# A change to a kernel

A Trainium2 kernel in Tile for eight cores. Each change is traced through the code before it is run; then its result is given, and at the end why.

## The reference

~~~python
import numpy as np
import jax
import jax.numpy as jnp
def _softmax(x, axis=-1):
    return jax.nn.softmax(x, axis=axis)
def _gelu(x):
    return jax.nn.gelu(x, approximate=True)
def _silu(x):
    return jax.nn.silu(x)
def _sigmoid(x):
    return jax.nn.sigmoid(x)
def _layernorm(x, axis=-1, eps=1e-5):
    m = jnp.mean(x, axis=axis, keepdims=True)
    v = jnp.var(x, axis=axis, keepdims=True)
    return (x - m) / jnp.sqrt(v + eps)
def _scatter_add(tgt, idx, src, axis=0):
    return tgt.at[idx].add(src)
def _segment_sum(src, seg, n):
    return jax.ops.segment_sum(src, seg, n)
kernel_name = 'mk_adj_preln_d2_adj_128_77babb'
def setup_float32(seed: int = 0):
    np.random.seed(seed)
    _w = jnp.asarray
    def _rec_inputs():
        import jax
        import jax.numpy as jnp
        _gk = jax.random.key(0)
        x = 7.22e-05 + 1 * jax.random.normal(jax.random.fold_in(_gk, 1), (8, 2048, 128), jnp.float32)
        _a = jax.random.bernoulli(jax.random.fold_in(_gk, 2), 0.0078125, (2048, 2048))
        _a = jnp.logical_or(_a, jnp.swapaxes(_a, -1, -2))
        _a = jnp.logical_or(_a, jnp.eye(2048, dtype=bool))
        _af = _a.astype(jnp.float32)
        _af = _af * jax.random.uniform(jax.random.fold_in(_gk, 3), (2048, 2048), jnp.float32, 0.05, 0.000976562)
        adj = _af
        return x, adj
    x, adj = _rec_inputs()
    def _L0_gnn_setup():
        import jax, jax.numpy as jnp
        import numpy as np
        B, N, F_IN, F_OUT, ORDERS = (32, 2048, 128, 128, 2)
        NUM_MATRICES = 2 * ORDERS + 1
        def _cheb_hops(x0, A, orders):
            hops = []
            x1 = jnp.einsum('bnf,nw->bwf', x0, A)
            hops.append(x1)
            xk_1, xk_2 = (x1, x0)
            for _ in range(2, orders + 1):
                x2 = 2.0 * jnp.einsum('bnf,nw->bwf', xk_1, A) - xk_2
                hops.append(x2)
                xk_1, xk_2 = (x2, xk_1)
            return hops
        key = jax.random.key(0)
        k1, k2, k3, k4, k5 = jax.random.split(key, 5)
        X = jax.random.normal(k1, (B, N, F_IN), dtype=jnp.float32)
        A1 = jax.random.uniform(k2, (N, N), dtype=jnp.float32) * (2.0 / N)
        A2 = jax.random.uniform(k3, (N, N), dtype=jnp.float32) * (2.0 / N)
        stdv = 1.0 / np.sqrt(F_OUT)
        Theta1 = jax.random.uniform(k4, (F_IN * NUM_MATRICES, F_OUT), dtype=jnp.float32, minval=-stdv, maxval=stdv)
        bias = jax.random.uniform(k5, (F_OUT,), dtype=jnp.float32, minval=-stdv, maxval=stdv)
        return {'X': X, 'A1': A1, 'A2': A2, 'Theta1': Theta1, 'bias': bias}
    _L0_gnn_all = _L0_gnn_setup()
    _L0_gnn_in = {k: v for k, v in _L0_gnn_all.items() if k in ('Theta1', 'bias', )}
    del _L0_gnn_all
    def _L1_gnn_setup():
        import jax, jax.numpy as jnp
        import numpy as np
        B, N, F_IN, F_OUT = (4, 4096, 128, 128)
        NEG_SLOPE = 0.2
        EDGE_PROB = 0.05
        key = jax.random.key(0)
        kx, ka, kw, ks, kd = jax.random.split(key, 5)
        x = jax.random.normal(kx, (B, N, F_IN), dtype=jnp.float32)
        a = (jax.random.uniform(ka, (N, N)) < EDGE_PROB).astype(jnp.float32)
        a = a.at[jnp.arange(N), jnp.arange(N)].set(1.0)
        bw = float(np.sqrt(6.0 / (F_IN + F_OUT)))
        w = jax.random.uniform(kw, (F_IN, F_OUT), minval=-bw, maxval=bw, dtype=jnp.float32)
        ba = float(np.sqrt(6.0 / (1 + F_OUT)))
        a_src = jax.random.uniform(ks, (F_OUT,), minval=-ba, maxval=ba, dtype=jnp.float32)
        a_dst = jax.random.uniform(kd, (F_OUT,), minval=-ba, maxval=ba, dtype=jnp.float32)
        return {'x': x, 'a': a, 'w': w, 'a_src': a_src, 'a_dst': a_dst}
    _L1_gnn_all = _L1_gnn_setup()
    _L1_gnn_in = {k: v for k, v in _L1_gnn_all.items() if k in ('w', 'a_src', 'a_dst', )}
    del _L1_gnn_all
    return {
        "x": x,
        "adj": adj,
        "L0_gnn_Theta1": _L0_gnn_in["Theta1"],
        "L0_gnn_bias": _L0_gnn_in["bias"],
        "L1_gnn_w": _L1_gnn_in["w"],
        "L1_gnn_a_src": _L1_gnn_in["a_src"],
        "L1_gnn_a_dst": _L1_gnn_in["a_dst"],
    }
def reference_float32(x, adj, L0_gnn_Theta1, L0_gnn_bias, L1_gnn_w, L1_gnn_a_src, L1_gnn_a_dst):
    import jax
    import jax.numpy as jnp
    def _L0_gnn_ref(X, A1, A2, Theta1, bias):
        import jax, jax.numpy as jnp
        import numpy as np
        B, N, F_IN, F_OUT, ORDERS = (32, 2048, 128, 128, 2)
        NUM_MATRICES = 2 * ORDERS + 1
        def _cheb_hops(x0, A, orders):
            hops = []
            x1 = jnp.einsum('bnf,nw->bwf', x0, A)
            hops.append(x1)
            xk_1, xk_2 = (x1, x0)
            for _ in range(2, orders + 1):
                x2 = 2.0 * jnp.einsum('bnf,nw->bwf', xk_1, A) - xk_2
                hops.append(x2)
                xk_1, xk_2 = (x2, xk_1)
            return hops
        xs = [X] + _cheb_hops(X, A1, ORDERS) + _cheb_hops(X, A2, ORDERS)
        x = jnp.stack(xs, axis=2)
        b, n = (X.shape[0], X.shape[1])
        x = x.reshape(b, n, -1)
        out = jax.nn.relu(x @ Theta1 + bias)
        return out
    def _L1_gnn_ref(x, a, w, a_src, a_dst):
        import jax, jax.numpy as jnp
        import numpy as np
        B, N, F_IN, F_OUT = (4, 4096, 128, 128)
        NEG_SLOPE = 0.2
        EDGE_PROB = 0.05
        h = jnp.einsum('bnf,fo->bno', x, w)
        e_src = jnp.einsum('bno,o->bn', h, a_src)
        e_dst = jnp.einsum('bno,o->bn', h, a_dst)
        e = jax.nn.leaky_relu(e_src[:, :, None] + e_dst[:, None, :], negative_slope=NEG_SLOPE)
        mask = (a > 0)[None, :, :]
        e = jnp.where(mask, e, -jnp.inf)
        alpha = jax.nn.softmax(e, axis=-1)
        out = jnp.einsum('bij,bjo->bio', alpha, h)
        return out
    h = jnp.maximum(_layernorm(x, axis=-1), 0.0)
    x = x + _L0_gnn_ref(h, adj, adj, L0_gnn_Theta1, L0_gnn_bias)
    h = jnp.maximum(_layernorm(x, axis=-1), 0.0)
    x = x + _L1_gnn_ref(h, adj, L1_gnn_w, L1_gnn_a_src, L1_gnn_a_dst)
    return x
_drawn_inputs = setup_float32
def setup_float32(seed=0):
    import zlib
    import numpy as np
    out = dict(_drawn_inputs(seed))
    spreads = {}
    factors = {}
    for name, (base, spread) in spreads.items():
        noise = np.random.default_rng([zlib.crc32(name.encode()), seed]).standard_normal(out[name].shape)
        drawn = base * np.exp(spread * noise) if base else spread * noise
        out[name] = jnp.asarray(drawn.astype(out[name].dtype))
    for name, factor in factors.items():
        out[name] = (out[name] * factor).astype(out[name].dtype)
    return out
def setup_inputs():
    return {k: jnp.asarray(v).astype(jnp.bfloat16) for k, v in setup_float32(0).items()}
def reference(**inputs):
    out = reference_float32(**{k: v.astype(jnp.float32) for k, v in inputs.items()})
    return jax.tree.map(lambda v: v.astype(jnp.bfloat16), out)
~~~

## The kernel

This version passes the check below.

~~~python
from concourse import mybir, bass, libnrt
A = mybir.AluOpType
AF = mybir.ActivationFunctionType
BF = mybir.dt.bfloat16
F32 = mybir.dt.float32
E = mybir.EngineType
NB = 16
EPS = 1e-5
def input_shard_spec():
    return {"x": (("core_a", "core_b", "hbm"), None, None)}
def route(arm, dst_rank):
    lg = arm.logical - arm.logical % 8 + dst_rank
    lg %= libnrt.TRN2_NUM_CORES_PER_NODE
    pd = libnrt.logical_to_physical_core_id(lg, arm.node_id_4, trn_type="TRN2")
    ps = arm.pa.phys
    pa = libnrt.PhysicalAddress.from_phys(pd)
    assert pd // 8 == ps // 8
    return pa, libnrt.get_dma_mask_from_physical(ps, pd)
def arrivals(arm, dst_rank):
    n = 0
    base = arm.logical - arm.logical % 8
    pd = libnrt.logical_to_physical_core_id((base + dst_rank) % 128, arm.node_id_4, trn_type="TRN2")
    for r in range(8):
        ps = libnrt.logical_to_physical_core_id((base + r) % 128, arm.node_id_4, trn_type="TRN2")
        n += libnrt.get_dma_mask_from_physical(ps, pd).bit_count()
    return n
def kernel(tc, ins, outs):
    nc = tc.nc
    x, adj = ins["x"], ins["adj"]
    out = outs[0]
    pid = nc.partition_id()
    def rows(ap):
        return ap.rearrange("(c p t) f -> p c t f", c=4, t=4)
    evd = nc.dram_tensor("evd", [4, 8, 128, 512], BF)
    groups = [list(range(8))]
    with tc.sbuf_pool(name="sb", bufs=1) as sb, tc.sbuf_pool(name="wk", bufs=3) as wk, \
            tc.psum_pool(name="pp", bufs=2) as pp:
        xs = sb.tile([128, NB, 128], BF, name="xs")
        a = [sb.tile([128, 2048], BF, name=f"a{k}") for k in range(NB)]
        th = sb.tile([128, 5, 128], BF, name="th")
        wext = sb.tile([128, 129], BF, name="wext")
        bias = sb.tile([128, 128], BF, name="bias")
        nc.vector.memset(bias[:], 0.0)
        zer = sb.tile([128, 512], BF, name="zer")
        nc.vector.memset(zer[:], 0.0)
        one0 = sb.tile([128, 128], BF, name="one0")
        nc.vector.memset(one0[:], 0.0)
        nc.vector.memset(one0[0:1, :], 1.0)
        asd = sb.tile([128, 2, 128], BF, name="asd")
        for c in range(4):
            nc.sync.dma_start(out=xs[:, 4 * c:4 * c + 4, :], in_=rows(x[0])[:, c])
        av = rows(adj)
        for k in range(NB):
            nc.sync.dma_start(out=a[k][:], in_=av[:, k // 4, k % 4])
        nc.sync.dma_start(out=th[:], in_=ins["L0_gnn_Theta1"].rearrange("(m f) o -> f m o", m=5))
        nc.sync.dma_start(out=wext[:, 0:128], in_=ins["L1_gnn_w"][:, :])
        nc.sync.dma_start(out=bias[0:1, :], in_=ins["L0_gnn_bias"].rearrange("(a f) -> a f", a=1))
        nc.sync.dma_start(out=asd[:, 0, :], in_=ins["L1_gnn_a_src"].rearrange("(a f) -> a f", a=1).to_broadcast([128, 128]))
        nc.sync.dma_start(out=asd[:, 1, :], in_=ins["L1_gnn_a_dst"].rearrange("(a f) -> a f", a=1).to_broadcast([128, 128]))
        own = sb.tile([128, 2048], BF, name="own")
        nc.sync.dma_start(out=own[:], in_=adj.rearrange("(s t) w -> s t w", t=4)[bass.ds((pid // 4 + 2) * 128, 128), bass.ds(pid % 4, 1), :]
                          .rearrange("s a w -> s (a w)"))
        idn = sb.tile([128, 128], BF, name="idn")
        nc.gpsimd.memset(idn[:], 0.0)
        nc.gpsimd.affine_select(out=idn[:], in_=idn[:], pattern=[[-1, 128]], compare_op=A.not_equal,
                                fill=1.0, base=0, channel_multiplier=1)
        epst = sb.tile([128, 1], F32, name="epst")
        nc.gpsimd.memset(epst[:], EPS)
        def layernorm(src, dst, nd):
            n = src.shape[1]
            st = wk.tile([128, 4, 6], F32, name="st")
            mv = wk.tile([128, 4, 2], F32, name="mv")
            for t in range(n):
                nc.vector.bn_stats(st[:, t, :], src[:, t, :])
                nc.vector.bn_aggr(mv[:, t, :], st[:, t, :])
            rs = wk.tile([128, 4], F32, name="rs")
            nc.scalar.activation(rs[:, 0:n], mv[:, 0:n, 1], AF.Ln, bias=epst[:])
            nc.scalar.activation(rs[:, 0:n], rs[:, 0:n], AF.Exp, scale=-0.5)
            if nd < n:
                nm = wk.tile([128, 4], F32, name="nm")
                nc.vector.scalar_tensor_tensor(nm[:, nd:n], mv[:, nd:n, 0], -1.0, rs[:, nd:n], A.mult, A.mult)
            if nd:
                tmp = wk.tile([128, 4, 128], BF, name="lnt", bufs=2)
                for t in range(nd):
                    nc.vector.tensor_scalar(tmp[:, t, :], src[:, t, :], mv[:, t, 0:1], rs[:, t:t + 1], A.subtract, A.mult)
                nc.vector.tensor_scalar(dst[:, 0:nd, :], tmp[:, 0:nd, :], 0.0, None, A.max)
            for t in range(nd, n):
                nc.scalar.activation(dst[:, t, :], src[:, t, :], AF.Relu, bias=nm[:, t:t + 1], scale=rs[:, t:t + 1])
        nc.scalar.preload_act_table_set("natural_log_exp_and_others")
        h0 = [sb.tile([128, 4, 128], BF, name=f"h0_{c}") for c in range(4)]
        h0T = [sb.tile([128, 8, 128], BF, name=f"h0T_{c}") for c in range(2)]
        with tc.manual_schedule(engines={mybir.EngineType.Activation}):
            for c in range(4):
                layernorm(xs[:, 4 * c:4 * c + 4, :], h0[c][:], 4 if c == 0 else 2)
        t24 = wk.tile([128, 128], F32, name="t24", bufs=1)
        nc.vector.tensor_tensor(t24[:], th[:, 2, :], th[:, 4, :], A.add)
        thA = sb.tile([128, 128], BF, name="thA")
        nc.vector.tensor_tensor(thA[:], th[:, 0, :], t24[:], A.subtract)
        thB = sb.tile([128, 128], BF, name="thB")
        nc.vector.tensor_tensor(thB[:], th[:, 1, :], th[:, 3, :], A.add)
        thC = sb.tile([128, 128], BF, name="thC")
        nc.vector.tensor_scalar(thC[:], t24[:], 2.0, None, A.mult)
        wa = sb.tile([128, 2], F32, name="wa")
        for q in range(2):
            tmp = wk.tile([128, 128], F32, name="wtmp", bufs=1)
            nc.vector.tensor_tensor(tmp[:], wext[:, 0:128], asd[:, q, :], A.mult)
            nc.vector.reduce_sum(wa[:, q:q + 1], tmp[:], axis=mybir.AxisListType.X)
        nc.vector.tensor_copy(wext[:, 128:129], wa[:, 1:2])
        wsb = sb.tile([128, 128], BF, name="wsb")
        nc.vector.memset(wsb[:], 1.0)
        nc.vector.tensor_scalar(wsb[:], wsb[:], wa[:, 0:1], None, A.mult)
        mA = [[sb.tile([128, 4, 512], BF, name=f"mA{jc}{ic}") for ic in range(2)] for jc in range(4)]
        mB = [sb.tile([128, 8, 512], BF, name=f"mB{jc}") for jc in range(4)]
        wv = [a[k][:].rearrange("p (c q t) -> p c t q", c=4, t=4) for k in range(NB)]
        wo = own[:].rearrange("p (c q t) -> p c t q", c=4, t=4)
        p1T = [sb.tile([128, 512], BF, name=f"p1T{c}") for c in range(4)]
        p1v = [p1T[c][:].rearrange("p (q t) -> p t q", t=4) for c in range(4)]
        with tc.psum_pool(name="p1", bufs=1) as p1:
            acc = [p1.tile([128, 512], F32, name=f"acc{q}") for q in range(4)]
            for w in range(10):
                nc.tensor.matmul(acc[w % 4][:], lhsT=zer[:, 0:128], rhs=zer[:], start=True, stop=True)
            for k in range(NB):
                for q in range(4):
                    nc.tensor.matmul(acc[q][:], lhsT=h0[k // 4][:, k % 4, :], rhs=a[k][:, 512 * q:512 * q + 512],
                                     start=(k == 0), stop=(k == NB - 1))
                if k < 8 and k % 2 == 1:
                    for jc in range(4):
                        pt = pp.tile([128, 4, 256], BF, name="pt")
                        for t in range(4):
                            for kk in range(2):
                                nc.tensor.transpose(pt[:, t, 128 * kk:128 * kk + 128], wv[k - 1 + kk][:, jc, t, :], idn[:])
                        i0 = 128 * ((k - 1) % 4)
                        nc.vector.tensor_scalar(mA[jc][k // 4][:, :, i0:i0 + 256], pt[:], 0.0, None, A.is_gt)
                if k in (9, 11):
                    h = (k - 9) // 2
                    pt = pp.tile([128, 8, 128], BF, name="pt")
                    for j in range(8):
                        nc.tensor.transpose(pt[:, j, :], h0[2 * h + j // 4][:, j % 4, :], idn[:])
                    nc.scalar.copy(h0T[h][:], pt[:])
            ms = tc.manual_schedule(engines={E.PE, E.DVE, E.Activation, E.Pool})
            ms.__enter__()
            evac = [nc.vector.tensor_copy, nc.scalar.copy]
            Z = h0
            pz = [None] * 4
            def zin(c):
                pz[c] = pp.tile([128, 4, 128], F32, name="pz")
                for t in range(4):
                    nc.tensor.matmul(pz[c][:, t, :], lhsT=h0T[c // 2][:, 4 * (c % 2) + t, :], rhs=thB[:], start=True, stop=False)
                    nc.tensor.matmul(pz[c][:, t, :], lhsT=p1v[c][:, t, :], rhs=thC[:], start=False, stop=True)
            for q in range(4):
                evac[q % 2](p1T[q][:], acc[q][:])
            for c in range(4):
                zin(c)
                evac[c % 2](Z[c][:], pz[c][:])
        cc_cm = tc.collective(replica_groups=groups, shared_outs=[m[:] for m in mB] + [evd[:, :, :, :]], sems=8)
        cc = cc_cm.__enter__()
        mo = [sb.tile([128, 512], BF, name=f"mo{jc}") for jc in range(4)]
        def own_half(h):
            pt = pp.tile([128, 8, 128], BF, name="pt")
            for j in range(8):
                nc.tensor.transpose(pt[:, j, :], wo[:, 2 * h + j // 4, j % 4, :], idn[:])
            for g in range(2):
                nc.vector.tensor_scalar(mo[2 * h + g][:].rearrange("p (a b) -> p a b", a=4), pt[:, 4 * g:4 * g + 4, :], 0.0, None, A.is_gt)
                jc = 2 * h + g
                cc.remote_dma_broadcast_einops(mB[jc][:], mo[jc][:], remote_sem=cc.sems[jc], repeat="R p f -> S p R f")
        x1 = [sb.tile([128, 4, 128], F32, name=f"x1_{c}") for c in range(4)]
        hh = [sb.tile([128, 4, 129], BF, name=f"hh{c}") for c in range(4)]
        dq = [sb.tile([128, 4], F32, name=f"dq{c}") for c in range(4)]
        dv = [sb.tile([128, 4], F32, name=f"dv{c}") for c in range(4)]
        r = own[:].rearrange("p (a b) -> p a b", a=4)
        h2T = [p1T[c][:].rearrange("p (a b) -> p a b", a=4) for c in range(4)]
        pzs, lns, sd = {}, {}, {}
        def hop2(g, lo, hi):
            c, h = g // 2, g % 2
            if lo == 0:
                pzs[g] = pp.tile([128, 2, 128], F32, name="pz")
            for m in range(lo, hi):
                t, k = 2 * h + m // 18, m % 18
                o = pzs[g][:, m // 18, :]
                if k < NB:
                    nc.tensor.matmul(o, lhsT=wv[k][:, c, t, :], rhs=Z[k // 4][:, k % 4, :], start=(k == 0), stop=False)
                elif k == NB:
                    nc.tensor.matmul(o, lhsT=h0T[c // 2][:, 4 * (c % 2) + t, :], rhs=thA[:], start=False, stop=False)
                else:
                    nc.tensor.matmul(o, lhsT=one0[:], rhs=bias[:], start=False, stop=True)
        def xv(g):
            return x1[g // 2][:, 2 * (g % 2):2 * (g % 2) + 2, :]
        def post1(g):
            nc.vector.scalar_tensor_tensor(xv(g), pzs[g][:], 0.0, xs[:, 2 * g:2 * g + 2, :], A.max, A.add)
            st = wk.tile([128, 4, 6], F32, name="st")
            mv = wk.tile([128, 4, 2], F32, name="mv")
            for t in range(2):
                nc.vector.bn_stats(st[:, t, :], xv(g)[:, t, :])
            for t in range(2):
                nc.vector.bn_aggr(mv[:, t, :], st[:, t, :])
            rs = wk.tile([128, 4], F32, name="rs")
            nc.scalar.activation(rs[:, 0:2], mv[:, 0:2, 1], AF.Ln, bias=epst[:])
            nc.scalar.activation(rs[:, 0:2], rs[:, 0:2], AF.Exp, scale=-0.5)
            lns[g] = mv, rs
        def post2(g):
            mv, rs = lns[g]
            nm = wk.tile([128, 4], F32, name="nm")
            nc.vector.scalar_tensor_tensor(nm[:, 0:2], mv[:, 0:2, 0], -1.0, rs[:, 0:2], A.mult, A.mult)
            h2 = wk.tile([128, 2, 128], BF, name="h2", bufs=3)
            for t in range(2):
                nc.scalar.activation(h2[:, t, :], xv(g)[:, t, :], AF.Relu, bias=nm[:, t:t + 1], scale=rs[:, t:t + 1])
            lns[g] = h2
        def post3(g):
            c, h = g // 2, g % 2
            pt = pp.tile([128, 2, 128], BF, name="pt")
            for t in range(2):
                nc.tensor.transpose(pt[:, t, :], lns[g][:, t, :], idn[:])
            nc.scalar.copy(h2T[c][:, 2 * h:2 * h + 2, :], pt[:])
        def post4(g):
            c, h = g // 2, g % 2
            b = slice(2 * h, 2 * h + 2)
            ps = pp.tile([128, 258], F32, name="ps", tag="pt")
            for t in range(2):
                nc.tensor.matmul(ps[:, 256 + t:257 + t], lhsT=h2T[c][:, 2 * h + t, :], rhs=wext[:, 128:129], start=True, stop=True)
            nc.tensor.matmul(ps[:, 0:256], lhsT=wsb[:], rhs=h2T[c][:, b, :].rearrange("p a b -> p (a b)"), start=True, stop=True)
            ph = pp.tile([128, 2, 128], F32, name="ph", tag="pt")
            for t in range(2):
                nc.tensor.matmul(ph[:, t, :], lhsT=h2T[c][:, 2 * h + t, :], rhs=wext[:, 0:128], start=True, stop=True)
            nc.scalar.activation(dq[c][:, b], ps[:, 256:258], AF.Exp, scale=0.8)
            nc.scalar.activation(r[:, c, 256 * h:256 * h + 256], ps[:, 0:256], AF.Exp, scale=0.8)
            nc.scalar.activation(dv[c][:, b], ps[:, 256:258], AF.Exp, scale=0.2)
            sd[g] = ph
        def post5(g):
            c, h = g // 2, g % 2
            b = slice(2 * h, 2 * h + 2)
            for t in range(2):
                nc.scalar.activation(hh[c][:, 2 * h + t, 0:128], sd[g][:, t, :], AF.Copy, scale=dv[c][:, 2 * h + t:2 * h + t + 1])
            nc.scalar.copy(hh[c][:, b, 128], dv[c][:, b])
        spare = []
        def ts(jc, j0, j1, ics):
            nj, w = j1 - j0, 512 * len(ics)
            tt = spare.pop() if spare else wk.tile([128, 2048], BF, name="tt", bufs=6)[:]
            tt = tt[:, 0:nj * w].rearrange("p (j w) -> p j w", j=nj)
            rr = r[:, ics[0]:ics[-1] + 1, :].rearrange("p a b -> p (a b)")
            for t in range(nj):
                nc.vector.tensor_scalar(tt[:, t, :], rr, dq[jc][:, j0 + t:j0 + t + 1], 1.0, A.mult, A.max)
            return jc, j0, j1, ics, tt
        def tm(h, eng=None):
            jc, j0, j1, ics, tt = h
            for n, ic in enumerate(ics):
                w = tt[:, :, 512 * n:512 * n + 512]
                if ic < 2:
                    m = mA[jc][ic][:, j0:j1, :]
                else:
                    m = mB[jc][:, 4 * (ic - 2):4 * (ic - 2) + 4, 128 * j0:128 * j1].rearrange("p i (j b) -> p i j b", j=j1 - j0)
                    w = w.rearrange("p j (i b) -> p i j b", i=4)
                (eng or nc.vector).tensor_tensor(m, m, w, A.mult)
        def P(jc, jb, ic, ib):
            if ic < 2:
                return mA[jc][ic][:, jb, 128 * ib:128 * ib + 128]
            return mB[jc][:, 4 * (ic - 2) + ib, 128 * jb:128 * jb + 128]
        pg = {}
        done = {}
        def gat(ic, jcs, p2):
            if ic not in pg:
                pool, tag = [(p2, "pg0"), (p2, "pg1"), (pp, "pz"), (pp, "pt")][ic]
                pg[ic] = [pool.tile([128, 2, 129], F32, name=f"pg{ic}_{h}", tag=tag) for h in range(2)]
                done[ic] = 0
                for h in range(2):
                    nc.tensor.matmul(pg[ic][h][:].rearrange("p a b -> p (a b)"), lhsT=zer[:, 0:128], rhs=zer[:, 0:258],
                                     start=True, stop=False, skip_group_check=True)
            for jc in jcs:
                done[ic] += 1
                for jb in range(4):
                    for t in range(4):
                        nc.tensor.matmul(pg[ic][t // 2][:, t % 2, :], lhsT=P(jc, jb, ic, t), rhs=hh[jc][:, jb, :],
                                         start=False, stop=(done[ic] == 4 and jb == 3), skip_group_check=True)
        res = {}
        def fin(ic):
            res[ic] = wk.tile([128, 4, 128], BF, name="res", bufs=4)
            for h in range(2):
                rc = wk.tile([128, 2], F32, name="rc")
                nc.vector.reciprocal(rc[:], pg[ic][h][:, :, 128])
                for t in range(2):
                    nc.vector.scalar_tensor_tensor(res[ic][:, 2 * h + t, :], pg[ic][h][:, t, 0:128], rc[:, t:t + 1],
                                                   x1[ic][:, 2 * h + t, :], A.mult, A.add)
        ov = out[:, :, :].rearrange("r (c p t) f -> c r p (t f)", c=4, t=4)
        def send(ics):
            for arm in tc.SwitchCoreId([mybir.EngineType.Pool], n=256):
                pa, mask = route(arm, 0)
                for ic in ics:
                    cc.remote_dma(evd[ic, arm.logical % 8], res[ic][:].rearrange("p a b -> p (a b)"),
                                  remote_sem=cc.sems[4 + ic], pid=pa.pnc, routing_id=pa.rid, dma_engine_mask=mask)
                if arm.logical % 8 == 0:
                    for ic in ics:
                        cc.wait_inc(cc.sems[4 + ic], arrivals(arm, 0), acquire=[evd[ic]])
            for ic in ics:
                nc.sync.dma_start(out=ov[ic], in_=evd[ic], cond=pid == 0)
        with tc.psum_pool(name="p2", bufs=2) as p2:
            PL = nc.gpsimd
            hop2(0, 0, 36)
            post1(0)
            own_half(0)
            own_half(1)
            hop2(1, 0, 36)
            post2(0)
            post1(1)
            hop2(2, 0, 6)
            post3(0)
            hop2(2, 6, 18)
            post4(0)
            post2(1)
            post5(0)
            hop2(2, 18, 36)
            post1(2)
            hop2(3, 0, 6)
            post3(1)
            hop2(3, 6, 18)
            post4(1)
            post2(2)
            post5(1)
            hop2(3, 18, 36)
            tm(ts(0, 0, 4, [0]), PL)
            post1(3)
            hop2(4, 0, 6)
            post3(2)
            hop2(4, 6, 18)
            post4(2)
            post2(3)
            post5(2)
            hop2(4, 18, 36)
            tm(ts(1, 0, 2, [0]))
            post1(4)
            hop2(5, 0, 6)
            post3(3)
            hop2(5, 6, 18)
            post4(3)
            post2(4)
            post5(3)
            hop2(5, 18, 36)
            tm(ts(1, 0, 4, [1]), PL)
            post1(5)
            hop2(6, 0, 6)
            post3(4)
            hop2(6, 6, 18)
            post4(4)
            tm(ts(1, 2, 4, [0]))
            post2(5)
            post5(4)
            hop2(6, 18, 36)
            tm(ts(0, 0, 4, [1]), PL)
            post1(6)
            hop2(7, 0, 6)
            post3(5)
            hop2(7, 6, 18)
            post4(5)
            e1 = ts(2, 0, 2, [0, 1])
            post2(6)
            post5(5)
            tm(e1)
            hop2(7, 18, 36)
            post1(7)
            for jc in range(4):
                cc.wait_inc(cc.sems[jc], 16, acquire=[mB[jc][:]])
            gat(0, [0], p2)
            post3(6)
            gat(0, [1], p2)
            gat(1, [], p2)
            post4(6)
            post2(7)
            post5(6)
            spare.extend(a[k][:] for k in range(NB))
            tm(ts(0, 0, 4, [2]), PL)
            tm(ts(2, 2, 4, [0, 1]))
            gat(1, [0, 1], p2)
            post3(7)
            gat(0, [2], p2)
            post4(7)
            post5(7)
            gat(1, [2], p2)
            tm(ts(1, 0, 4, [2]))
            tm(ts(0, 0, 4, [3]), PL)
            tm(ts(2, 0, 4, [2]))
            tm(ts(3, 0, 2, [0, 1]))
            tm(ts(3, 2, 4, [0, 1]))
            gat(2, [1, 0, 2], p2)
            gat(0, [3], p2)
            gat(1, [3], p2)
            e1 = ts(3, 0, 2, [2, 3])
            fin(0)
            send([0])
            fin(1)
            send([1])
            tm(e1)
            tm(ts(3, 2, 4, [2, 3]))
            gat(2, [3], p2)
            e1 = ts(1, 0, 4, [3])
            fin(2)
            send([2])
            tm(e1)
            tm(ts(2, 0, 4, [3]))
            gat(3, [0, 3, 1, 2], p2)
            fin(3)
            send([3])
        ms.__exit__(None, None, None)
        cc_cm.__exit__(None, None, None)
~~~

## The check

Each version is built for the chip and then run in the instruction-level simulator with its race detector on. The run must end, and the outputs must be finite and agree with the reference within bounds. A version can fail by a data race, a semaphore race, a deadlock, NaN or inf, wrong values, a read of memory that it has not written, or a refusal by the build. The simulator fills memory that was never written with NaN and refuses most reads of bytes that still belong to an earlier tile. Tile gives a tile its slot at its first write; tiles of one tag take their slots in the order in which the code first writes them, while other ready work may be reordered; a deadlock over slots is found when the kernel is built. The race detector takes semaphore waits and drains, with what follows from them, as order. Queue order serves between TensorE's matmuls and transposes, except in the row-tile case below; on another engine it does not order a compute instruction's write after an earlier compute instruction's read, whatever the distance. It also counts as data races, when nothing orders them, two engines on one PSUM bank and 32-partition quadrant, reads included; two matmuls from different row tiles of one tiling mode into one bank and quadrant; and two Pool instructions in which different Q7 cores both read or both write the same 16 partitions, the cores being counted from each operand's start partition. A wait on an engine's compute instruction covers its earlier compute instructions. Most reads of SBUF or PSUM bytes last written under another tensor's name are refused, padding included.

## Change 1, to the kernel above

~~~diff
--- before.py
+++ after.py
@@ -52,7 +52,8 @@
         av = rows(adj)
         for k in range(NB):
             nc.sync.dma_start(out=a[k][:], in_=av[:, k // 4, k % 4])
-        nc.sync.dma_start(out=th[:], in_=ins["L0_gnn_Theta1"].rearrange("(m f) o -> f m o", m=5))
+            if k == 12:
+                nc.sync.dma_start(out=th[:], in_=ins["L0_gnn_Theta1"].rearrange("(m f) o -> f m o", m=5))
         nc.sync.dma_start(out=wext[:, 0:128], in_=ins["L1_gnn_w"][:, :])
         nc.sync.dma_start(out=bias[0:1, :], in_=ins["L0_gnn_bias"].rearrange("(a f) -> a f", a=1))
         nc.sync.dma_start(out=asd[:, 0, :], in_=ins["L1_gnn_a_src"].rearrange("(a f) -> a f", a=1).to_broadcast([128, 128]))
@@ -100,15 +101,6 @@
         nc.vector.tensor_tensor(thB[:], th[:, 1, :], th[:, 3, :], A.add)
         thC = sb.tile([128, 128], BF, name="thC")
         nc.vector.tensor_scalar(thC[:], t24[:], 2.0, None, A.mult)
-        wa = sb.tile([128, 2], F32, name="wa")
-        for q in range(2):
-            tmp = wk.tile([128, 128], F32, name="wtmp", bufs=1)
-            nc.vector.tensor_tensor(tmp[:], wext[:, 0:128], asd[:, q, :], A.mult)
-            nc.vector.reduce_sum(wa[:, q:q + 1], tmp[:], axis=mybir.AxisListType.X)
-        nc.vector.tensor_copy(wext[:, 128:129], wa[:, 1:2])
-        wsb = sb.tile([128, 128], BF, name="wsb")
-        nc.vector.memset(wsb[:], 1.0)
-        nc.vector.tensor_scalar(wsb[:], wsb[:], wa[:, 0:1], None, A.mult)
         mA = [[sb.tile([128, 4, 512], BF, name=f"mA{jc}{ic}") for ic in range(2)] for jc in range(4)]
         mB = [sb.tile([128, 8, 512], BF, name=f"mB{jc}") for jc in range(4)]
         wv = [a[k][:].rearrange("p (c q t) -> p c t q", c=4, t=4) for k in range(NB)]
@@ -142,27 +134,49 @@
             evac = [nc.vector.tensor_copy, nc.scalar.copy]
             Z = h0
             pz = [None] * 4
-            def zin(c):
+            def zB(c):
                 pz[c] = pp.tile([128, 4, 128], F32, name="pz")
                 for t in range(4):
-                    nc.tensor.matmul(pz[c][:, t, :], lhsT=h0T[c // 2][:, 4 * (c % 2) + t, :], rhs=thB[:], start=True, stop=False)
-                    nc.tensor.matmul(pz[c][:, t, :], lhsT=p1v[c][:, t, :], rhs=thC[:], start=False, stop=True)
+                    nc.tensor.matmul(pz[c][:, t, :], lhsT=h0T[c // 2][:, 4 * (c % 2) + t, :], rhs=thB[:], start=(t == 0), stop=False,
+                                     skip_group_check=True)
+            def zC(c):
+                for t in range(4):
+                    nc.tensor.matmul(pz[c][:, t, :], lhsT=p1v[c][:, t, :], rhs=thC[:], start=False, stop=True,
+                                     skip_group_check=True)
+                evac[c % 2](Z[c][:], pz[c][:])
+            own_t = []
+            def own_half(h):
+                pt = pp.tile([128, 8, 128], BF, name="pt")
+                for j in range(8):
+                    nc.tensor.transpose(pt[:, j, :], wo[:, 2 * h + j // 4, j % 4, :], idn[:])
+                own_t.append(pt)
             for q in range(4):
                 evac[q % 2](p1T[q][:], acc[q][:])
-            for c in range(4):
-                zin(c)
-                evac[c % 2](Z[c][:], pz[c][:])
+            zB(0)
+            zB(1)
+            own_half(0)
+            zC(0)
+            zC(1)
+            zB(2)
+            zB(3)
+            zC(2)
+            zC(3)
+            own_half(1)
         cc_cm = tc.collective(replica_groups=groups, shared_outs=[m[:] for m in mB] + [evd[:, :, :, :]], sems=8)
         cc = cc_cm.__enter__()
         mo = [sb.tile([128, 512], BF, name=f"mo{jc}") for jc in range(4)]
-        def own_half(h):
-            pt = pp.tile([128, 8, 128], BF, name="pt")
-            for j in range(8):
-                nc.tensor.transpose(pt[:, j, :], wo[:, 2 * h + j // 4, j % 4, :], idn[:])
-            for g in range(2):
-                nc.vector.tensor_scalar(mo[2 * h + g][:].rearrange("p (a b) -> p a b", a=4), pt[:, 4 * g:4 * g + 4, :], 0.0, None, A.is_gt)
-                jc = 2 * h + g
-                cc.remote_dma_broadcast_einops(mB[jc][:], mo[jc][:], remote_sem=cc.sems[jc], repeat="R p f -> S p R f")
+        for jc in range(4):
+            nc.vector.tensor_scalar(mo[jc][:].rearrange("p (a b) -> p a b", a=4), own_t[jc // 2][:, 4 * (jc % 2):4 * (jc % 2) + 4, :], 0.0, None, A.is_gt)
+            cc.remote_dma_broadcast_einops(mB[jc][:], mo[jc][:], remote_sem=cc.sems[jc], repeat="R p f -> S p R f")
+        wa = sb.tile([128, 2], F32, name="wa")
+        for q in range(2):
+            tmp = wk.tile([128, 128], F32, name="wtmp", bufs=1)
+            nc.vector.tensor_tensor(tmp[:], wext[:, 0:128], asd[:, q, :], A.mult)
+            nc.vector.reduce_sum(wa[:, q:q + 1], tmp[:], axis=mybir.AxisListType.X)
+        nc.vector.tensor_copy(wext[:, 128:129], wa[:, 1:2])
+        wsb = sb.tile([128, 128], BF, name="wsb")
+        nc.vector.memset(wsb[:], 1.0)
+        nc.vector.tensor_scalar(wsb[:], wsb[:], wa[:, 0:1], None, A.mult)
         x1 = [sb.tile([128, 4, 128], F32, name=f"x1_{c}") for c in range(4)]
         hh = [sb.tile([128, 4, 129], BF, name=f"hh{c}") for c in range(4)]
         dq = [sb.tile([128, 4], F32, name=f"dq{c}") for c in range(4)]
@@ -194,11 +208,11 @@
             for t in range(2):
                 nc.vector.bn_aggr(mv[:, t, :], st[:, t, :])
             rs = wk.tile([128, 4], F32, name="rs")
-            nc.scalar.activation(rs[:, 0:2], mv[:, 0:2, 1], AF.Ln, bias=epst[:])
-            nc.scalar.activation(rs[:, 0:2], rs[:, 0:2], AF.Exp, scale=-0.5)
             lns[g] = mv, rs
         def post2(g):
             mv, rs = lns[g]
+            nc.scalar.activation(rs[:, 0:2], mv[:, 0:2, 1], AF.Ln, bias=epst[:])
+            nc.scalar.activation(rs[:, 0:2], rs[:, 0:2], AF.Exp, scale=-0.5)
             nm = wk.tile([128, 4], F32, name="nm")
             nc.vector.scalar_tensor_tensor(nm[:, 0:2], mv[:, 0:2, 0], -1.0, rs[:, 0:2], A.mult, A.mult)
             h2 = wk.tile([128, 2, 128], BF, name="h2", bufs=3)
@@ -261,15 +275,13 @@
                 pool, tag = [(p2, "pg0"), (p2, "pg1"), (pp, "pz"), (pp, "pt")][ic]
                 pg[ic] = [pool.tile([128, 2, 129], F32, name=f"pg{ic}_{h}", tag=tag) for h in range(2)]
                 done[ic] = 0
-                for h in range(2):
-                    nc.tensor.matmul(pg[ic][h][:].rearrange("p a b -> p (a b)"), lhsT=zer[:, 0:128], rhs=zer[:, 0:258],
-                                     start=True, stop=False, skip_group_check=True)
             for jc in jcs:
                 done[ic] += 1
                 for jb in range(4):
                     for t in range(4):
                         nc.tensor.matmul(pg[ic][t // 2][:, t % 2, :], lhsT=P(jc, jb, ic, t), rhs=hh[jc][:, jb, :],
-                                         start=False, stop=(done[ic] == 4 and jb == 3), skip_group_check=True)
+                                         start=(done[ic] == 1 and jb == 0 and t % 2 == 0),
+                                         stop=(done[ic] == 4 and jb == 3), skip_group_check=True)
         res = {}
         def fin(ic):
             res[ic] = wk.tile([128, 4, 128], BF, name="res", bufs=4)
@@ -294,87 +306,45 @@
         with tc.psum_pool(name="p2", bufs=2) as p2:
             PL = nc.gpsimd
             hop2(0, 0, 36)
-            post1(0)
-            own_half(0)
-            own_half(1)
-            hop2(1, 0, 36)
-            post2(0)
-            post1(1)
-            hop2(2, 0, 6)
-            post3(0)
-            hop2(2, 6, 18)
-            post4(0)
-            post2(1)
-            post5(0)
-            hop2(2, 18, 36)
-            post1(2)
-            hop2(3, 0, 6)
-            post3(1)
-            hop2(3, 6, 18)
-            post4(1)
-            post2(2)
-            post5(1)
-            hop2(3, 18, 36)
-            tm(ts(0, 0, 4, [0]), PL)
-            post1(3)
-            hop2(4, 0, 6)
-            post3(2)
-            hop2(4, 6, 18)
-            post4(2)
-            post2(3)
-            post5(2)
-            hop2(4, 18, 36)
-            tm(ts(1, 0, 2, [0]))
-            post1(4)
-            hop2(5, 0, 6)
-            post3(3)
-            hop2(5, 6, 18)
-            post4(3)
-            post2(4)
-            post5(3)
-            hop2(5, 18, 36)
-            tm(ts(1, 0, 4, [1]), PL)
-            post1(5)
-            hop2(6, 0, 6)
-            post3(4)
-            hop2(6, 6, 18)
-            post4(4)
-            tm(ts(1, 2, 4, [0]))
-            post2(5)
-            post5(4)
-            hop2(6, 18, 36)
-            tm(ts(0, 0, 4, [1]), PL)
-            post1(6)
-            hop2(7, 0, 6)
-            post3(5)
-            hop2(7, 6, 18)
-            post4(5)
-            e1 = ts(2, 0, 2, [0, 1])
-            post2(6)
-            post5(5)
-            tm(e1)
-            hop2(7, 18, 36)
+            extra = {2: lambda: tm(ts(0, 0, 4, [0]), PL), 3: lambda: tm(ts(1, 0, 2, [0])), 4: lambda: tm(ts(1, 0, 4, [1]), PL),
+                     5: lambda: tm(ts(1, 2, 4, [0])), 6: lambda: tm(ts(0, 0, 4, [1]), PL)}
+            for g in range(7):
+                post1(g)
+                if g > 0:
+                    hop2(g + 1, 0, 3)
+                    post3(g - 1)
+                    hop2(g + 1, 3, 10)
+                    post4(g - 1)
+                    post2(g)
+                    post5(g - 1)
+                    hop2(g + 1, 10, 36)
+                else:
+                    post2(g)
+                    hop2(g + 1, 0, 36)
+                if g in extra:
+                    extra[g]()
             post1(7)
             for jc in range(4):
                 cc.wait_inc(cc.sems[jc], 16, acquire=[mB[jc][:]])
+            post3(6)
             gat(0, [0], p2)
-            post3(6)
-            gat(0, [1], p2)
-            gat(1, [], p2)
             post4(6)
             post2(7)
             post5(6)
+            gat(0, [1], p2)
             spare.extend(a[k][:] for k in range(NB))
             tm(ts(0, 0, 4, [2]), PL)
-            tm(ts(2, 2, 4, [0, 1]))
             gat(1, [0, 1], p2)
             post3(7)
-            gat(0, [2], p2)
+            tm(ts(2, 0, 2, [0, 1]))
+            gat(1, [], p2)
             post4(7)
             post5(7)
+            tm(ts(2, 2, 4, [0, 1]))
+            gat(0, [2], p2)
             gat(1, [2], p2)
+            tm(ts(0, 0, 4, [3]), PL)
             tm(ts(1, 0, 4, [2]))
-            tm(ts(0, 0, 4, [3]), PL)
             tm(ts(2, 0, 4, [2]))
             tm(ts(3, 0, 2, [0, 1]))
             tm(ts(3, 2, 4, [0, 1]))
~~~

### Trace

1. Hunks in order.
   - The `th` load moves into the adjacency load loop, at `k == 12`.
   - The `wa`/`wsb`/`wext[:, 128:129]` block moves from before the first hop to after the broadcasts. Its tag is `wtmp`, `bufs=1`.
   - `zin` splits into `zB` and `zC`, with one start per `pz` bank. `own_half` now only transposes (tag `pt`) and sits among them. The `mo` compares and broadcasts (`cc.sems[0..3]`) move to right after the collective opens.
   - `Ln`/`Exp` move from `post1` to `post2` (tags `mv`, `rs`).
   - `gat` loses its zeroing matmuls. Its start flag moves to the first real matmul of each `pg` tile.
   - The unrolled hop-2 sequence becomes a loop over `g`. The `ts`/`tm`/`gat` calls after it are partly reordered.

2. `th`: is it still loaded exactly once? `range(16)` reaches 12 once. The readers `t24`, `thA` and `thB` come later in the code under the same name, so Tile makes them wait for the DMA. Closed.

3. `wa` block: who reads it first? `wext[:, 128:129]` and `wsb` are read in `post4(0)`, which the loop reaches at g=1, after the block. `wext[:, 0:128]` and `asd` come from DMA. For q=0 and then q=1, the second `wtmp` takes the one slot after the first `reduce_sum`, both on VectorE in code order, so no slot cycle arises. The tiles are the same as before, so the SBUF total does not grow.

4. `zB`/`zC`: does one start serve four column groups? `pz[c]` is 4·128·4 = 2048 bytes, exactly one bank.
   - t=0 has `start=(t == 0)`. The Trainium skill's PSUM page says such a matmul clears the bits of the whole 2 KiB bank over the quadrants written, and M=128 covers all four.
   - t=1, 2 and 3 with start False meet clear bits and overwrite, then set them. Nothing stale is added.
   - `zC` with start False meets set bits on all 512 columns and adds. No later start hits that bank before the evacuation.
   - `ms` keeps PE in code order, so t=0 comes first. Between `zB(0)` and `zC(0)` come only `zB(1)` in the other `pz` slot and the transposes in a `pt` slot, which are other banks.

5. Slots of `pz`: 0 and 1 go to the two slots. `zB(2)` needs slot 0, freed by the copy in `zC(0)`, already issued and dependent only on earlier PE work. `zB(3)` likewise follows the copy in `zC(1)`. `hop2(0)` then follows the copy of `zC(2)`. No cycle.
   Does writing `Z[c]`, which is `h0[c]`, destroy a needed input? `zB(2)` reads `h0T` and `thB`. The readers of `h0` are the first-hop matmuls and the transposes at k=9 and 11, all earlier. Tile orders the write after them.

6. `own_half`: both `pt` slots (2048 bytes each) are held by `own_t[0]` and `own_t[1]` until the `mo` compares. The earlier holders, the k=9 and k=11 tiles, end with the ScalarE copies to `h0T`, queued ahead. The next `pt` writer is `post3(0)`, after all four compares on VectorE. Those compares need only the transposes. The index check is jc=0 → tile 0 blocks 0..3, jc=1 → blocks 4..7, jc=3 → tile 1 blocks 4..7, as before.
   `own` is later overwritten through `r` by `post4`. The transposes that read it are recorded earlier, so that write waits for them.
   PSUM space is four `acc` banks plus two `pt` and two `pz`, making 8. `p2` opens after `p1` closes and takes four.

7. Broadcasts: are sources and counts unchanged? `mo[jc]` is written just before each send, `cc.sems[jc]` gets one send per core, and `cc.wait_inc(cc.sems[jc], 16, acquire=[mB[jc][:]])` stands unchanged before any reader of `mB`. The sends still lie after `cc_cm.__enter__()`. No core touches `mB` locally before that wait: the first local access is `tm(ts(0, 0, 4, [2]), PL)`. How the builder announces readiness to peers is not in the printed lines, but the position inside the collective is kept.

8. `Ln`/`Exp` move: is `rs` read unwritten? `post2` writes `rs` before `nm` and `Relu` read it. It gets its slot there, in order of g. `mv[g]` lives from `post1(g)` to `post2(g)`, with no other `mv` first written between, so three slots are ample.

9. The loop, by hand.
   - g=0: `post1(0)`, `post2(0)`, `hop2(1)`.
   - g=1: `post1(1)`, m 0..2 of `hop2(2)`, `post3(0)`, m 3..9, `post4(0)`, `post2(1)`, `post5(0)`, m 10..35.
   - g=6: `post1(6)`, then `hop2(7)` interleaved with `post3(5)`, `post4(5)`, `post2(6)` and `post5(5)`. Then `post1(7)`.

   `hop2` creates its tile at lo=0, and ranges 0–3, 3–10 and 10–36 cover 36. For `hop2(2)` the slot of `pzs[0]` was freed by `post1(0)`. Columns of t=1 start at m=18, when the first group is complete, so its clear loses nothing.
   `pt` slots run pt, ps, ph: ph needs the slot freed by the `h2T` copy. The next pt needs ps, freed by the exps. The next ps needs ph, freed by `post5`, queued earlier on ScalarE. ScalarE's `Relu` waits on `nm`, which VectorE reaches right after `post1(g)`. No cross wait closes.

10. Extras: are their inputs written in time? g=2 uses `dq[0]` columns 0..3 and `r[:,0]`: `post4(0)` and `post4(1)` are done. g=3 uses `dq[1]` 0..1: `post4(2)` runs at g=3. g=4 uses `dq[1]` 0..3 and `r[:,1]`: `post4(3)` runs at g=4. g=5 and g=6 use the same data.
    Five `tt` tiles fill five of six slots. Then 16 spares serve the remaining 12 calls. `a[k]` is last read by `hop2(7)` in code before `spare.extend`, and is rewritten before each read.

11. Tail: does each `gat` follow its masks' multiplication, and is each mask multiplied once?
    - `gat(0,[0])`: jc0/ic0 at g=2. `gat(0,[1])`: halves at g=3 and g=5. `gat(1,[0,1])`: g=6 and g=4.
    - `gat(0,[2])` and `gat(1,[2])` follow both `ts(2, …, [0, 1])` halves.
    - `ts(0, 0, 4, [3])` reads `r[:,3]`, after `post4(7)`. `gat(2,[1,0,2])` follows jc 0, 1 and 2 of ic 2.
    - jc3 and ic3 calls stay. Sixteen pairs each appear once.

    `hh[2]` is complete after `post5(5)` at g=6, `hh[3]` after `post5(7)`.

12. `gat` start flags: `done` becomes 1 for the first jc listed. At jb=0, t=0 starts `pg[ic][0]` and t=2 starts `pg[ic][1]`, each 2·129·4 = 1032 bytes in its own bank. t=1 and t=3 find clear bits and overwrite. From jb=1 every column adds. Can the empty `gat(1, [], p2)` leave a tile without a start? It now follows `gat(1, [0, 1], p2)`, so it does nothing; `done[1]` is 2. For ic=2 the first jc is 1 with done 1, so the start holds. All 258 columns read by `fin` are written.

13. Pool work: in-place products on 128 partitions from partition 0 for every operand, so each core touches only its own. No PSUM operand is given to Pool.

14. Weighing: no fault was found. The riskiest access is the start-False matmul into columns not yet written in a bank (`zB` t=1..3, `gat` t=1 and 3). It is closed by the bank-wide clear of the preceding start in PE order. The forecast is that the version will pass, with residual doubt over the builder's handling of the new interleaving.

Verdict before the run: it passes the check (chance of passing: 89 in 100).

### Result

The version passed the check.

## Why change 1 passed

A near version gave wrong values:

~~~text
AssertionError: relative error 2.065895e-01 > 2e-2
assert 0.2065894722087869 < 0.02
~~~

From that version to this one:

~~~diff
--- before.py
+++ after.py
@@ -138,5 +138,5 @@
                 pz[c] = pp.tile([128, 4, 128], F32, name="pz")
                 for t in range(4):
-                    nc.tensor.matmul(pz[c][:, t, :], lhsT=h0T[c // 2][:, 4 * (c % 2) + t, :], rhs=thB[:], start=True, stop=False,
+                    nc.tensor.matmul(pz[c][:, t, :], lhsT=h0T[c // 2][:, 4 * (c % 2) + t, :], rhs=thB[:], start=(t == 0), stop=False,
                                      skip_group_check=True)
             def zC(c):
@@ -276,7 +276,4 @@
                 pg[ic] = [pool.tile([128, 2, 129], F32, name=f"pg{ic}_{h}", tag=tag) for h in range(2)]
                 done[ic] = 0
-                for h in range(2):
-                    nc.tensor.matmul(pg[ic][h][:].rearrange("p a b -> p (a b)"), lhsT=zer[:, 0:128], rhs=zer[:, 0:258],
-                                     start=True, stop=False, skip_group_check=True)
             for jc in jcs:
                 done[ic] += 1
@@ -284,5 +281,6 @@
                     for t in range(4):
                         nc.tensor.matmul(pg[ic][t // 2][:, t % 2, :], lhsT=P(jc, jb, ic, t), rhs=hh[jc][:, jb, :],
-                                         start=False, stop=(done[ic] == 4 and jb == 3), skip_group_check=True)
+                                         start=(done[ic] == 1 and jb == 0 and t % 2 == 0),
+                                         stop=(done[ic] == 4 and jb == 3), skip_group_check=True)
         res = {}
         def fin(ic):
~~~

The easiest place to break is the split of `zin` into `zB` and `zC`. One `pz` tile holds four column groups in one bank (4·128·4 = 2048 bytes), and `zC` adds to all four with `start=False` after `zB` has written all four.

The deciding rule is from the Trainium skill's PSUM page: a first matmul clears the written-bits of the whole 2 KiB bank on the quadrants it writes, and a later matmul without that flag overwrites wherever the bit is clear.

The near version had `start=True` on every `t`. The start at t=3 came last and left only columns 384 to 511 marked. `zC` then overwrote t=0, 1 and 2 instead of adding, so three of four blocks of every `Z[c]` lost their `thB` term. That gives finite wrong values, matching `relative error 2.065895e-01 > 2e-2`; the message names no line, so the tie rests on the diff. Its other hunk does not make the fault: the near version's `gat` clears and zeroes each `pg` bank with one start and then only adds, as the kernel before the change does, and that kernel passes.

With `start=(t == 0)` one clear comes first, t=1 to 3 overwrite on clear bits, and `zC` adds everywhere. The older `zin` also had `start=True` per `t`, but each `thC` matmul followed its `thB` matmul directly, before the next clear.

The trace in hindsight. The forecast was right. Step 4 decided it: one start for four groups in one bank, with no later clear before the evacuation. Step 12 applies the same reading to `gat`.

The recounts agree: 2048 and 1032 bytes, eight banks, ranges covering 36, five plus 12 `ts` calls, 16 pairs, and 16 counts per broadcast semaphore.

Step 7 left open how readiness reaches the peers, since those lines are not printed; the pass shows no fault there in the simulator. The doubt in step 14 over the builder and the new interleaving is settled for the build. A run on a chip: not run.

To carry over. When matmul groups sharing a PSUM bank are split so that all first halves precede all second halves, check that only the first matmul into that bank and quadrant carries `start`, and that no other start falls there before the second halves are done.
